# A change to a kernel

A Trainium2 kernel in raw Bass. Each change is traced through the code before it is run; then its result is given, and at the end why.

## The inputs

From the reference program:

~~~python
kernel_name = 'mk_gnn_preln_d4_gnn_r8_8a9d0d'
~~~

The reference program's inputs, by name, type and shape:

~~~text
x: float32 [6250, 128]
src: int32 [106250]
dst: int32 [106250]
edge_attr_128: float32 [106250, 128]
L0_gnn_g_token: float32 [1, 128]
L0_gnn_Wg_in_w: float32 [128, 128]
L0_gnn_Wg_in_b: float32 [128]
L0_gnn_ln1_g: float32 [128]
L0_gnn_ln1_b: float32 [128]
L0_gnn_eps: float32 []
L0_gnn_msg_w: float32 [128, 128]
L0_gnn_msg_b: float32 [128]
L0_gnn_lin_w: float32 [128, 128]
L0_gnn_lin_b: float32 [128]
L0_gnn_ln2_g: float32 [128]
L0_gnn_ln2_b: float32 [128]
L0_gnn_Wq: float32 [128, 64]
L0_gnn_Wk: float32 [128, 64]
L0_gnn_Wphi: float32 [64]
L0_gnn_Wy_w: float32 [128, 128]
L0_gnn_Wy_b: float32 [128]
L0_gnn_We_w: float32 [64, 128]
L0_gnn_We_b: float32 [128]
L0_gnn_ln3_g: float32 [128]
L0_gnn_ln3_b: float32 [128]
L0_gnn_ffn_w1: float32 [128, 256]
L0_gnn_ffn_b1: float32 [256]
L0_gnn_ffn_w2: float32 [256, 128]
L0_gnn_ffn_b2: float32 [128]
L1_gnn_u: float32 [64, 128]
L1_gnn_W0: float32 [128, 384]
L1_gnn_b0: float32 [128]
L1_gnn_W1: float32 [128, 128]
L1_gnn_b1: float32 [128]
L1_gnn_W2: float32 [128, 128]
L1_gnn_b2: float32 [128]
L1_gnn_g0: float32 [128]
L1_gnn_bt0: float32 [128]
L1_gnn_g1: float32 [128]
L1_gnn_bt1: float32 [128]
L1_gnn_g2: float32 [128]
L1_gnn_bt2: float32 [128]
L2_gnn_W_self: float32 [128, 128]
L2_gnn_W_inter: float32 [128, 128]
L3_gnn_W_msg: float32 [128, 128]
L3_gnn_b_msg: float32 [128]
L3_gnn_w_ih: float32 [384, 128]
L3_gnn_w_hh: float32 [384, 128]
L3_gnn_b_ih: float32 [384]
L3_gnn_b_hh: float32 [384]
L3_gnn_ln_gamma: float32 [128]
L3_gnn_ln_beta: float32 [128]
~~~

## The kernel

This version passes the check below. Parts that the changes do not touch are left out, as marked.

~~~python
import math
from contextlib import ExitStack
import concourse.bass as bass
from concourse import mybir
F32 = mybir.dt.float32
I32 = mybir.dt.int32
BF16 = mybir.dt.bfloat16
ALU = mybir.AluOpType
ACT = mybir.ActivationFunctionType
AX = mybir.AxisListType
P = 128
D = 128
N = 6250
E = 106250
NB = -(-N // P)
# ... lines 16 to 20 left out
EJ = E // P
ER = E - EJ * P
EC = EJ + 1
BT = 10
RING = 2 * BT
CHUNKS = -(-(E // P + NB) // RING) * RING
TURNS = CHUNKS // RING
BATCHES = CHUNKS // BT
BSTRIDE = 12
# ... lines 30 to 33 left out
PAY = D + 3
ROW = D + PAY
# ... lines 36 to 61 left out
for _n, _w in (("ident", P), ("strict", P), ("ones", P), ("iota", 2 * P), ("before", NB), ("upto", NB),
               ("blocks", NB), ("starts", NB), ("part", 1), ("gbase", P // 4)):
# ... lines 64 to 83 left out
def gnn_kernel(nc, x, src, dst, edge_attr, chunk_numbers, const, weights, rows, out):
    ctx = ExitStack()
    with ctx:
# ... lines 87 to 105 left out
        arena = sb("arena", [P, RING * ROW + 2 * (BT * P + 64) + BT * P + GB * KY + 2 * BT * ATTN + NB * ATTN])
        A_OH = RING * ROW
# ... lines 108 to 111 left out
        ring = arena[:, 0:A_OH].rearrange("p (k w) -> p k w", w=ROW)
# ... lines 113 to 118 left out
        onehot = oh_f[:, 0:RING * P].rearrange("p (k s) -> p k s", k=RING)
        identb = sb("identb", [P, P], BF16)
        meta_s = sb("meta_s", [P, CHUNKS + 2 * BT, 2])
# ... lines 122 to 126 left out
        ends = meta_s[:, 0:EC, :]
        blk_s = sb("blk_s", [1, BATCHES * BSTRIDE], I32)
# ... lines 129 to 155 left out
        ps = ctx.enter_context(nc.psum_tensor("ps", [P, 8 * 512], F32))
        def c_(n, lo=0, hi=None):
            a, w = CONST[n]
            return cst[:, a + lo:a + (w if hi is None else hi)]
# ... lines 160 to 165 left out
        def over(v, n):
            return v.unsqueeze(1).to_broadcast([P, n, v.shape[1]])
        def along(v, w):
            return v.unsqueeze(2).to_broadcast([P, v.shape[1], w])
# ... lines 170 to 227 left out
        HW_ = 3 * D + 2
        hspw = arena[:, A_OH:A_OH + NB * HW_ // 2].bitcast(BF16).rearrange("p (b w) -> p b w", w=HW_)
        hsp = hspw[:, :, 0:3 * D].rearrange("p b (s d) -> p b s d", d=D)
# ... lines 231 to 237 left out
        arows = [ring[:, 0:BT, :], ring[:, BT:RING, :], behind]
# ... lines 239 to 250 left out
        MCOL = 7 * 512
        iota_ps = ps[:, MCOL:MCOL + 2 * P]
# ... lines 253 to 263 left out
        names = ("k_counts k_sums pad_ready pos_ready "
                 "g_in g_out xn1_ready stored zeroed f_put dg_hot dg_mm w_T w_Tc d_wide b_hot b_ps b_ev hsp p_half d_free k_step k_cnt f_hot f_ps f_row f_idx f_done f_step added "
                 "t_mm t_ev n1_T n1_Tc n1_msg n1_t n1_lin n1_z n1_qky n1_q n1_ky ky_stored "
# ... lines 267 to 273 left out
        S = {n: sem(n) for n in names}
        s_pay = [sem(f"s_pay{i}") for i in range(2)]
        s_oh = [sem(f"s_oh{i}") for i in range(2)]
# ... lines 277 to 287 left out
        class Chain:
# ... lines 289 to 295 left out
            def loop(self, turn, per):
                self.turn, self.per, self.first = turn, per, self.n
            def end(self, turns):
                assert self.n - self.first == self.per, (self.n - self.first, self.per)
                self.turn = None
                self.n = self.first + self.per * turns
        block = ctx.enter_context(nc.Block())
        def hold(eng):
            eng.sem_inc(S["s_hold"], 1)
        SCAT_TURNS = EJ // RING
        SCAT_LEFT = EJ - SCAT_TURNS * RING
# ... lines 307 to 311 left out
        def columns_done(slot):
            return SCAT_TURNS + (slot <= SCAT_LEFT)
        def row_base(slot, n):
            if slot >= RING:
                uses = -(-(PADS - (slot - RING)) // BT) + (0 if n < 2 else len(range(2, BATCHES, ADEEP)))
# ... lines 317 to 320 left out
        def free(eng, n, bt, deep=2):
            eng.wait_ge(S["s_ps"], bt * BT + (PS0[n] + RING - (deep - 1) * BT))
        def product(n, bt, k):
            return bt * BT + (PS0[n] + RING + k + 1)
        IDX0 = [2 * SCAT_TURNS + 2]
# ... lines 326 to 332 left out
        def _(sp):
# ... lines 334 to 344 left out
            for h in range(2):
                sp.dma_start(ring[:, h * BT:(h + 1) * BT, D:2 * D], ea[:, h * BT:(h + 1) * BT, :])\
                    .then_inc(s_pay[h], 16)
# ... lines 348 to 350 left out
            with sp.Fori(1, SCAT_TURNS) as turn:
                for h in range(2):
                    for k in range(BT):
                        sp.wait_ge(s_row[h * BT + k], turn * 16)
                    sp.dma_start(ring[:, h * BT:(h + 1) * BT, D:2 * D],
                                 ea[:, bass.ds(turn * RING + h * BT, BT), :]).then_inc(s_pay[h], 16)
            for k in range(BT):
                sp.wait_ge(s_row[k], SCAT_TURNS * 16)
            sp.dma_start(ring[:, 0:BT, D:2 * D], ea[:, SCAT_TURNS * RING:EJ, :]).then_inc(s_pay[0], 16)
            sp.wait_ge(s_row[BT], SCAT_TURNS * 16)
            sp.dma_start(ring[0:ER, BT, D:2 * D], edge_attr[EJ * P:E, :]).then_inc(s_pay[1], 16)
# ... lines 362 to 368 left out
            with sp.Fori(0, TURNS) as turn:
                for h in range(2):
                    free(sp, 0, turn * 2 + h)
                    sp.dma_start(ring[:, h * BT:(h + 1) * BT, D:ROW],
                                 pl[:, bass.ds(turn * RING + h * BT, BT), :]).then_inc(s_pay[h], 16)
# ... lines 374 to 408 left out
        def _(pool):
            def batch(n, bt, lot, table, width, count=BT, deep=2):
                pool.wait_ge(S["s_idx"], bt + (IDX0[n] + 1))
                pool.wait_ge(S["s_ps"], bt * BT + (PS0[n] + RING - (deep - 1) * BT - BT // 2))
                hold(pool)
                for k in range(lot, lot + count):
                    if k == lot + BT // 2:
                        free(pool, n, bt, deep)
                        hold(pool)
                    to = ring[:, k, 0:width] if k < RING else arows[2][:, k - RING, 0:width]
# ... lines 419 to 421 left out
            def general(n, table, nodes_, at_least):
                w = pool.alloc_register(f"pool_wide{n}")
                pool.load([w], wide[0:1, 0:1])
                with pool.If_ne(w, 0):
                    pool.wait_ge(*at_least)
                    with pool.Fori(0, EC) as c:
                        pool.wait_ge(S["f_done"], c + (1 + EC * (n - 1)))
                        hold(pool)
                        pool.tensor_copy(idx[:, 0:1], nodes_[:, bass.ds(c, 1)]).then_inc(S["f_idx"], 1)
                        pool.wait_ge(S["f_idx"], c + (1 + EC * (n - 1)))
                        hold(pool)
                        pool.indirect_dma_start(
                            out=ring[:, 0, 0:D], out_offset=None, in_=table,
# ... lines 435 to 446 left out
            def meta(turn, h, count=BT):
                at_ = turn * RING + h * BT
                pool.tensor_copy(ring[:, h * BT:h * BT + count, 2 * D + 1:ROW], ends[:, bass.ds(at_, count), :])
                pool.tensor_copy(sidx[:, h * BT:h * BT + count], pos[:, bass.ds(at_, count)]).then_inc(S["s_idx"], 1)
            def scatter(turn, h, after=BT, first=False):
                pool.wait_ge(s_pay[h], turn * 16 + 16)
                pool.wait_ge(S["s_idx"], turn * 2 + h + 1)
                hold(pool)
                for k in range(BT):
                    if k == BT // 2:
# ... lines 457 to 459 left out
                        hold(pool)
                        meta(turn + h, 1 - h, after)
                    pool.indirect_dma_start(
                        out=payload,
                        out_offset=bass.IndirectOffsetOnAxis(ap=sidx[:, h * BT + k:h * BT + k + 1], axis=0),
                        in_=ring[:, h * BT + k, D:ROW], in_offset=None).then_inc(s_row[h * BT + k], 16)
# ... lines 466 to 472 left out
                        scatter(turn, h)
            turns(1, SEGS[1][0] // RING - 1)
            pool.wait_ge(S["pos_ready"], 2)
            turns(SEGS[1][0] // RING - 1, WTURN)
            pool.wait_ge(S["f_put"], 2)
            pool.wait_ge(S["stored"], 64)
            hold(pool)
            for g in range(GLO):
                pool.indirect_dma_start(
                    out=window(g).rearrange("p e w -> p (e w)"), out_offset=None, in_=fields,
                    in_offset=bass.IndirectOffsetOnAxis(ap=widx[0:NB, g:g + 1], axis=0)).then_inc(s_win, 16)
            turns(WTURN, SEGS[2][0] // RING - 1)
            pool.wait_ge(S["pos_ready"], 3)
            turns(SEGS[2][0] // RING - 1, SCAT_TURNS)
            scatter(SCAT_TURNS, 0, 1)
            pool.wait_ge(s_pay[1], SCAT_TURNS * 16 + 16)
            pool.wait_ge(S["s_idx"], 2 * SCAT_TURNS + 2)
            pool.indirect_dma_start(
                out=payload, out_offset=bass.IndirectOffsetOnAxis(ap=sidx[0:ER, BT:BT + 1], axis=0),
                in_=ring[0:ER, BT, D:ROW], in_offset=None).then_inc(s_row[BT], 16)
            pads(EARLY, PADS)
# ... lines 494 to 499 stand in the diff
            with pool.Fori(0, BATCHES // ADEEP) as turn:
                for h in range(ADEEP):
                    batch(1, turn * ADEEP + h, h * BT, ky_table, KY, deep=ADEEP)
            assert BATCHES % ADEEP == 1
            batch(1, BATCHES - 1, 0, ky_table, KY, deep=ADEEP)
            pool.wait_ge(S["n3_st"], 16 * NG + 16)
            pool.wait_ge(S["zeroed"], 3)
            general(2, h2_table, idx_d, (S["p_half"], 2 * PB + 2 * NB))
            pool.wait_ge(S["n4_st"], 16)
            pool.wait_ge(S["zeroed"], 4)
            general(3, h3_table, idx_d, (S["p_half"], 2 * PB + 4 * NB))
        @block.vector
        def _(dve):
            chain = Chain(dve, dve_step)
            v = nc.vector
            def bucket():
                dve.wait_ge(s_keys, 32)
                chain(v.tensor_scalar(hi_i, key_i, 7, None, ALU.arith_shift_right))
                chain(v.tensor_scalar(lo_i, key_i, P - 1, None, ALU.bitwise_and))
                v.tensor_copy(ends[:, :, 0], lo_i)
                v.tensor_copy(ends[:, :, 1], oth_i)
                chain(v.tensor_copy(hi, hi_i))
                chain(v.memset(pos, 0.0))
                a = CONST["blocks"][0]
                spare = (*spares, *spares, masks[0].bitcast(F32))
                dve.sem_inc(S["k_cnt"], 2)
                with dve.Fori(0, NB // 7) as b7:
                    for j in range(7):
                        dve.wait_ge(S["k_cnt"], b7 * 7 + (j + 1))
                        v.tensor_scalar(spare[j], hi, cst[:, bass.ds(b7 * 7 + (a + j), 1)], 0.0, ALU.is_equal, ALU.add,
                                        accum_out=cnt[:, bass.ds(b7 * 7 + j, 1)]).then_inc(S["k_cnt"], 1)
                dve.wait_ge(S["k_cnt"], NB + 2)
                v.memset(st[:, 0:1], 0.0).then_inc(S["k_counts"], 1)
                dve.wait_ge(S["k_sums"], 1)
                chain(v.tensor_scalar(chint[0:NB, 0:1], psC[0:NB, 0:1], float(P - 1), None, ALU.add))
                chain(v.tensor_scalar(chint[0:NB, 1:2], chint[0:NB, 0:1], 7, None, ALU.arith_shift_right))
                chain(v.tensor_scalar(chcol[0:NB, 0:1], chint[0:NB, 1:2], 1.0, None, ALU.max))
                v.tensor_scalar(chb[0:NB, :], c_("ones")[0:NB, :], chcol[0:NB, 0:1], float(P), ALU.mult, ALU.mult)\
                    .then_inc(S["k_counts"], 1)
                dve.wait_ge(S["k_sums"], 2)
                chain(v.tensor_scalar(tm1[:, :], psC[:, 64:64 + NB], 1.0, None, ALU.subtract))
                chain(v.tensor_copy(endt[:, :], psC[:, 128:128 + NB]))
                chain(v.tensor_copy(chcol[0:NB, 1:2], psC[0:NB, 256:257]))
                v.tensor_scalar(ge, chunks[0:NB, :], chcol[0:NB, 1:2], None, ALU.is_ge)\
                    .then_inc(S["k_counts"], 1)
                chain(v.tensor_scalar(tt[:, :], psC[:, 192:192 + NB], c_("part"), None, ALU.add))
                chain(v.tensor_tensor(cnt[:, :], tt[:, :], endt[:, :], ALU.is_ge))
                v.scalar_tensor_tensor(padidx[:, 0:NB], cnt[:, :], FAR, tt[:, :], ALU.mult, ALU.add)\
                    .then_inc(S["pad_ready"], 1)
                dve.wait_ge(S["k_sums"], 3)
                chain(v.tensor_scalar(
                    blk_s[0:1, :].rearrange("p (b s) -> p b s", s=BSTRIDE)[:, :, 0:BT],
                    psA[0:1, 0:CHUNKS].rearrange("p (b k) -> p b k", k=BT), float(NB - 1), None, ALU.min))
                chain(v.tensor_copy(hi_ps, hi))
                def ranks(n, lo, hi_):
                    w = hi_ - lo
                    mask = [m_[:, 0:w] for m_ in masks]
                    csum = [c__[:, 0:w] for c__ in csum_ps]
                    to = pos[:, lo:hi_]
                    base = n * SEGN
                    def block_mask(b, i):
                        return v.tensor_scalar(mask[i], hi_ps[:, lo:hi_], cst[:, bass.ds(b + a, 1)], None, ALU.is_equal)
                    def block_count(b, i):
                        return v.tensor_tensor_scan(csum[i], one_ps.to_broadcast([P, w]), mask[i], tm1[:, bass.ds(b, 1)],
                                                    ALU.mult, ALU.add)
                    def carry(b, i):
                        return v.tensor_copy(tm1[:, bass.ds(b, 1)], csum[i][:, w - 1:w])
                    chain(block_mask(0, 0))
                    chain(block_count(0, 0))
                    chain(block_mask(1, 1))
                    dve.sem_inc(S["k_step"], 4)
                    with dve.Fori(0, (NB - 1) // 3) as b3:
                        for j in range(1, 4):
                            b = b3 * 3 + j
# ... lines 574 to 586 left out
            def norm(turn, x3, z3, lo=0, n=GB, done=None):
                hold(dve)
# ... lines 589 to 591 left out
                hold(dve)
# ... lines 593 to 630 left out
            def degrees():
                def hot(bt, h, count=DB):
                    dve.wait_ge(S["dg_mm"], bt + 1)
                    v.tensor_tensor(hot_lo[h][:, 0:count, :], over(iota_ps[:, 0:GLO], count),
                                    along(dst_lo[:, bass.ds(bt * DB, count)], GLO), ALU.is_equal)
                    v.tensor_tensor(hot_hi[h][:, 0:count, :], over(iota_ps[:, 0:NB], count),
                                    along(dst_hi[:, bass.ds(bt * DB, count)], NB), ALU.is_equal)\
# ... lines 638 to 646 left out
                v.tensor_scalar(chb[0:NB, 0:GLO], c_("ones", 0, GLO)[0:NB, :], ps[0:NB, 512:513], None, ALU.mult)\
# ... lines 648 to 650 left out
            def windows():
                dve.wait_ge(s_win, 16 * GLO)
                for i, (lo, hi_) in enumerate(((0, FIRST), (FIRST, GLO))):
                    w = wins[i][:, :, :, 1]
                    v.tensor_tensor(w, w, c_("gbase", lo, hi_)[0:NB, :].unsqueeze(2).to_broadcast([NB, hi_ - lo, WIN]),
                                    ALU.subtract).then_inc(S["dg_hot"], 1)
                dve.wait_ge(S["w_Tc"], 4)
                chain(v.tensor_scalar(inside, fw2, 0.0, None, ALU.is_ge))
                chain(v.scalar_tensor_tensor(member, fw2, float(P), inside, ALU.is_lt, ALU.mult))
                v.reduce_sum(st[:, 24:25], member, AX.X).then_inc(S["dg_hot"], 1)
                dve.wait_ge(S["dg_mm"], DBATCH + 5)
                v.tensor_scalar(wide[:, :], ps[0:1, 640:641], float(E), None, ALU.is_lt).then_inc(S["d_wide"], 1)
            def adjacency():
                with dve.Fori(0, NB) as b:
                    for h in range(2):
                        dve.wait_ge(S["b_ps"], b * (2 * SETS) + (h + 1) * SETS)
                        at_ = b * GLO + h * HALF
                        v.tensor_tensor(bkey[h], over(iota_ps[:, 0:KEYS], HALF),
                                        along(fw1[:, bass.ds(at_, HALF)], KEYS), ALU.is_equal)
                        v.tensor_tensor(blo[h], over(iota_ps[:, 0:P], HALF),
                                        along(fw2[:, bass.ds(at_, HALF)], P), ALU.is_equal).then_inc(S["b_hot"], 1)
                dve.wait_ge(S["b_ps"], (2 * NB + 2) * SETS)
# ... lines 673 to 678 stand in the diff
            def split(h3, to, s1):
                chain(v.tensor_copy(to[:, :, 0, :], h3))
                chain(v.tensor_tensor(s1, h3, to[:, :, 0, :], ALU.subtract))
                chain(v.tensor_copy(to[:, :, 1, :], s1))
                return v.tensor_tensor(to[:, :, 2, :], s1, to[:, :, 1, :], ALU.subtract)
            def by_dst(n):
                def sums(i, turn):
                    b = turn * PB + i
                    dve.wait_ge(S["p_half"], b * 2 + (2 * PB + 2 + 2 * NB * (n - 2)))
                    a = acc_p[:, bass.ds(b, 1), 0:D].rearrange("p a d -> p (a d)")
                    if n == 2:
                        v.tensor_copy(dgi[:, bass.ds(b, 1)], ps[:, i * 512 + 3 * D:i * 512 + 3 * D + 1])
                    v.reduce_sum(a, ps[:, i * 512:i * 512 + 3 * D].rearrange("p (s d) -> p d s", d=D), AX.X)\
                        .then_inc(S["d_free"], 1)
                with dve.Fori(0, PTURNS) as turn:
                    for i in range(PB):
                        sums(i, turn)
                sums(0, PTURNS)
                dve.wait_ge(S["d_free"], PB + NB * (n - 1))
                w = dve.alloc_register(f"dve_wide{n}")
                dve.load([w], wide[0:1, 0:1])
                with dve.If_ne(w, 0):
                    if n == 2:
                        v.memset(dgi[:, :], 0.0)
                    v.memset(ring[:, 0, D:D + 1], 1.0)
                    v.memset(big[:, 0:(NB + 1) * SW], 0.0).then_inc(S["f_step"], 1)
                    dve.wait_ge(S["f_step"], FSTEP * (n - 1) + 1)
                    with dve.Fori(0, EC) as c:
                        with dve.Fori(0, NB) as b:
                            i = c * NB + b
                            v.tensor_tensor(st[:, 0:1], key_d[:, bass.ds(c, 1)], c_("starts")[:, bass.ds(b, 1)],
                                            ALU.subtract).then_inc(S["f_step"], 1)
                            dve.wait_ge(S["f_step"], i * 2 + (2 + FSTEP * (n - 1)))
                            v.tensor_scalar(onehot[:, 0, :], c_("iota", 0, P), st[:, 0:1], None, ALU.is_equal)\
# ... lines 713 to 720 left out
                v.memset(st[:, 3:4], 0.0).then_inc(S["added"], 1)
            def by_src():
                dve.wait_ge(S["t_ev"], TBANKS)
                w = dve.alloc_register("dve_wide1")
                dve.load([w], wide[0:1, 0:1])
                with dve.If_ne(w, 0):
# ... lines 727 to 730 left out
                    with dve.Fori(0, EC) as c:
                        with dve.Fori(0, NB) as b:
                            i = c * NB + b
                            v.tensor_tensor(st[:, 0:1], src_key[:, bass.ds(c, 1)], c_("starts")[:, bass.ds(b, 1)],
                                            ALU.subtract).then_inc(S["f_step"], 1)
                            dve.wait_ge(S["f_step"], i * 2 + 2)
                            v.tensor_scalar(onehot[:, 0, :], c_("iota", 0, P), st[:, 0:1], None, ALU.is_equal)\
# ... lines 738 to 743 left out
                v.memset(st[:, 3:4], 0.0).then_inc(S["added"], 1)
# ... lines 745 to 749 left out
            v.memset(meta_s[:, CHUNKS:CHUNKS + 2 * BT, :], 0.0)
            chain(v.memset(one_ps, 1.0))
            v.memset(padrow[:, D + 1:D + 2], LOW).then_inc(S["pad_ready"], 1)
            chain(v.memset(ring[:, :, 2 * D:2 * D + 1], 1.0))
            dve.wait_ge(s_const, 32)
            v.tensor_copy(identb[:, :], c_("ident"))
            chain(v.tensor_copy(iota_ps, c_("iota")))
# ... lines 757 to 760 left out
            with dve.Fori(0, NG) as t:
                chain.loop(t, 5)
# ... lines 763 to 765 left out
            chain.end(NG)
            v.reduce_sum(early[2][:, 0:D], hst[:, :, :].rearrange("p b d -> p d b"), AX.X).then_inc(S["g_in"], 1)
            dve.wait_ge(S["g_out"], 1)
            chain(v.scalar_tensor_tensor(col[:, 0:1], psC[:, 0:1], 1.0 / N, w_("g_token"), ALU.mult, ALU.add))
            v.tensor_scalar(chb[:, :], c_("ones"), col[:, 0:1], None, ALU.mult).then_inc(S["g_in"], 1)
            dve.wait_ge(S["g_out"], 2)
            chain(v.tensor_tensor(early[2][:, 0:D], psC[:, 64:64 + D], r_("Wg_b"), ALU.add))
            chain(v.tensor_tensor(hst[:, :, :], hst[:, :, :], over(early[2][:, 0:D], NB), ALU.add))
            with dve.Fori(0, NG) as t:
                chain.loop(t, 5)
                xg = xn1[:, bass.ds(t * GB, GB), :]
                norm(t + NG, hst[:, bass.ds(t * GB, GB), :], g3(early[0]))
                chain(v.tensor_tensor(g3(early[1]), g3(early[0]), over(r_("ln1_g"), GB), ALU.mult))
                v.tensor_tensor(xg, g3(early[1]), over(r_("ln1_b"), GB), ALU.add).then_inc(S["xn1_ready"], 1)
            chain.end(NG)
            windows()
            adjacency()
            for t in range(NG):
                split(xn1[:, t * GB:(t + 1) * GB, :], hsp[:, t * GB:(t + 1) * GB, :, :], g3(aggT[:, 0:GW]))\
                    .then_inc(S["hsp"], 1)
                dve.wait_ge(S["hsp"], t + 1)
            by_src()
            dve.wait_ge(S["t_mm"], 2 * NB)
# ... lines 789 to 800 stand in the diff
                    dve.wait_ge(S["s_ps"], product(0, bt, k))
# ... lines 802 to 821 stand in the diff
                chain.loop(t, 14)
                T = temps
                for q in range(2):
                    chain(v.tensor_tensor(c3(T[3], q), over(r_("msg_b"), size(q)), along(deg[:, at(t, q)], D), ALU.mult))
                    dve.wait_ge(S["n1_msg"], t * 2 + (q + 1))
                    chain(v.scalar_tensor_tensor(c3(T[2], q), xn1[:, at(t, q), :], col[:, 1:2],
                                                 c3(psC, q), ALU.mult, ALU.add))
                    v.tensor_tensor(cols(T[2], q), cols(T[2], q), cols(T[3], q), ALU.add).then_inc(S["n1_t"], 1)
                for q in range(2):
                    dve.wait_ge(S["n1_lin"], t * 2 + (q + 3))
                    chain(v.tensor_tensor(c3(T[3], q), c3(psC, q), over(r_("lin_b"), size(q)), ALU.add))
                    hg = hst[:, at(t, q), :]
                    chain(v.scalar_tensor_tensor(hg, c3(T[3], q), 0.0, hg, ALU.max, ALU.add))
                    norm(t * 2 + (2 * NG + q), hg, c3(T[4], q), HALVES[q][0], size(q), "n1_z")
                for q in range(2):
                    lo, hi_ = HALVES[q]
                    dve.wait_ge(S["n1_q"], t * 2 + (q + 3))
                    dve.wait_ge(S["ky_stored"], t * 16 + 16)
                    pq = psB[:, lo * HID:hi_ * HID].rearrange("p (b d) -> p b d", d=HID)
                    v.tensor_copy(kyt[:, lo:hi_, 0:ATTN], pq[:, :, ATTN:2 * ATTN])
                    v.tensor_tensor(kyt[:, lo:hi_, ATTN:KY], pq[:, :, 2 * ATTN:HID], over(r_("Wy_b"), size(q)), ALU.add)\
                        .then_inc(S["n1_ky"], 1)
            chain.end(NG)
            dve.wait_ge(S["n1_q"], 2 * NG + 2)
            chain(v.memset(behind[:, :, D + 2 * ATTN:D + 2 * ATTN + 1], 1.0))
            chain(v.memset(ring[:, :, D + 2 * ATTN:D + 2 * ATTN + 1], 1.0))
# ... lines 848 to 850 left out
            def a_hot(bt, h):
                free(dve, 1, bt, ADEEP)
                for k in range(BT):
                    ins = v.tensor_scalar(abit[h][:, k, :], c_("iota", 0, P), meta_s[:, bass.ds(bt * BT + k, 1), 0], None,
                                          ALU.is_equal)
                ins.then_inc(S["a_hot"], 1)
            def a_args(bt, h, use):
                for k in range(h * BT, (h + 1) * BT):
                    dve.wait_ge(s_row[k], use * 16 + (16 + row_base(k, 1)))
# ... lines 860 to 862 left out
            def a_scores(bt, h):
                dve.wait_ge(S["a_e"], bt + 1)
                chain(v.tensor_tensor(pr, arows[h][:, :, KY:KY + ATTN], over(r_("phi"), BT), ALU.mult))
                chain(v.reduce_sum(sc[:, :], pr, AX.X))
                chain(v.scalar_tensor_tensor(sc[:, :], meta_s[:, bass.ds(bt * BT, BT), 0], 0.0, sc[:, :],
# ... lines 868 to 873 left out
            def a_sums(bt, h, bs, pairs):
                for k in range(2 * pairs.start, 2 * pairs.stop):
                    dve.wait_ge(S["s_ps"], product(1, bt, k | 1))
                    dve.wait_ge(S["a_free"], bt * BT + (2 * APAIRS + k))
                    a = acc_a[:, bass.ds(bs[k], 1), :].rearrange("p a d -> p (a d)")
                    p = ps[:, pair_at(h, k):pair_at(h, k) + AGW]
                    if k == 0:
                        v.tensor_copy(mblk[:, bass.ds(bs[0], BT)], mb[:, h:h + 1].to_broadcast([P, BT]))
# ... lines 882 to 891 left out
            with dve.Fori(0, BATCHES // ADEEP) as turn:
                chain.loop(turn, ADEEP * 4)
                for h in range(ADEEP):
                    bt, h1, h2 = turn * ADEEP + h, (h + 1) % ADEEP, (h + 2) % ADEEP
                    bs = blocks(blk_s, bt)
# ... lines 897 to 899 left out
                    a_sums(bt, h, bs, range(0, 1))
                    a_max(bt + 1)
                    a_sums(bt, h, bs, range(1, BT // 2))
            chain.end(BATCHES // ADEEP)
            bs = blocks(blk_s, BATCHES - 1)
            a_sums(BATCHES - 1, 0, bs, range(0, BT // 2))
# ... lines 906 to 914 left out
            with dve.Fori(0, NG) as t:
                chain.loop(t, 4 + 2 * (5 + 3) + 2 * (4 + 4))
# ... lines 917 to 922 left out
                for q in range(2):
                    lo, hi_ = HALVES[q]
                    g, hg = at(t, q), hst[:, at(t, q), :]
                    chain(v.tensor_tensor(c3(T[3], q), over(r_("We_b"), size(q)), along(acc_a[:, g, AGW - 1], D), ALU.mult))
# ... lines 927 to 929 left out
                    chain(v.tensor_tensor(c3(T[2], q), c3(T[2], q), along(st[:, 48 + lo:48 + hi_], D), ALU.mult))
                    chain(v.tensor_tensor(hg, hg, c3(T[2], q), ALU.add))
                    norm(t * 4 + (4 * NG + q), hg, c3(T[4], q), lo, size(q), "n2_z")
                for q in range(2):
                    lo, hi_ = HALVES[q]
                    g, hg = at(t, q), hst[:, at(t, q), :]
                    v.tensor_tensor(c3(T[7], q), att3[:, g, 0:D], along(tt[:, g], D), ALU.mult)
                    dve.wait_ge(S["n2_ffn"], t * 2 + (q + 1))
                    chain(v.tensor_tensor(c3(T[2], q), c3(psA, q), over(r_("ffn_b2"), size(q)), ALU.add))
# ... lines 939 to 945 left out
            chain.end(NG)
# ... lines 947 to 970 left out
            with dve.Fori(0, NG) as t:
                chain.loop(t, 10)
# ... lines 973 to 980 left out
                v.tensor_tensor(g3(T[4]), hg, along(outn[:, gs], D), ALU.mult).then_inc(S["n3_hs"], 1)
                dve.wait_ge(S["n3_hs"], t + 2)
                chain(split(g3(T[4]), hsp[:, gs, :, :], g3(T[3])))
            chain.end(NG)
            v.memset(hspw[:, :, 3 * D:3 * D + 1], 1.0).then_inc(S["hsp"], 1)
# ... lines 986 to 992 left out
            with dve.Fori(0, NG) as t:
                chain.loop(t, 2 * (3 + 4))
# ... lines 995 to 998 left out
                for q in range(2):
# ... lines 1000 to 1003 left out
                    chain(v.tensor_tensor(c3(T[7], q), c3(psB, q), along(inn[:, g], D), ALU.mult))
# ... lines 1005 to 1008 left out
            chain.end(NG)
# ... lines 1010 to 1021 left out
            chain(v.tensor_tensor(xs, xs, over(r_("beta"), NB), ALU.add))
# ... lines 1023 to 1044 left out
            def finish(t, q):
                dve.wait_ge(S["n5_hnT"], t * 2 + q + 3)
                norm(t * 2 + (11 * NG + q), c3(psA, q), c3(T[6], q), HALVES[q][0], size(q))
                chain(v.tensor_tensor(c3(T[6], q), c3(T[6], q), over(r_("gamma"), size(q)), ALU.mult))
# ... lines 1049 to 1064 left out
        def _(act):
            chain = Chain(act, act_step)
            a = nc.scalar
            def copy(out_, in_):
                return a.activation(out_, in_, ACT.Copy)
# ... lines 1070 to 1092 left out
            for r in range(4):
                act.wait_ge(S["w_T"], r + 1)
                for i, f in enumerate((fw1, fw2)):
                    bank = (2 + r % 2 * 2 + i) * 512
                    ins = copy(f.rearrange("p (h g) -> p g h", g=GLO)[:, r * RG:(r + 1) * RG, :],
                               ps[:, bank:bank + RG * NB].rearrange("p (g h) -> p g h", h=NB))
                ins.then_inc(S["w_Tc"], 1)
            def evict(turn, i):
                b = turn * 2 + i
                to = stage[i].rearrange("p (h g d) -> p g h d", h=NB, d=GD)
                for n in range(2 * SETS):
# ... lines 1104 to 1107 left out
                    copy(to[:, n * SETG:(n + 1) * SETG, :, :],
# ... lines 1109 to 1115 left out
                    evict(turn, i)
            evict(NB // 2, 0)
            def turned_load(i):
                r, b = divmod(i, NB)
                lo = sum(HP[:r]) * P
                if i >= PB:
                    act.wait_ge(S["t_mm"], i - PB + 1)
                a.dma_start_transpose(turned[i % PB][:, 0:HP[r] * P].rearrange("p (h s) -> p h s", s=P),
                                      atab[b:b + 1, :, lo:lo + HP[r] * P].rearrange("b p c -> (b p) c"))\
                    .then_inc(s_piece[i % PB], 16)
            def turned_out(r):
                act.wait_ge(S["t_mm"], (r + 1) * NB)
                first = sum(HP[:r]) * P
                for lo in range(0, HP[r] * P, 512):
                    hi_ = min(lo + 512, HP[r] * P)
                    copy(aggT[:, first + lo:first + hi_], ps[:, lo:hi_]).then_inc(S["t_ev"], 1)
            for i in range(2):
                act.wait_ge(s_stage[i], 16 + 16 * (NB // 2 + (i < NB % 2)))
            for i in range(NB + PB - 1):
                turned_load(i)
            turned_out(0)
            for i in range(NB + PB - 1, 2 * NB):
                turned_load(i)
            turned_out(1)
            act.wait_ge(S["added"], 1)
            act.wait_ge(S["s_free"], BANKS + CHUNKS)
            with act.Fori(0, NG) as t:
                T = temps
                for q in range(2):
                    copy(cols(T[1], q), aggT[:, bass.ds(t * GW + HALVES[q][0] * P, size(q) * P)])\
                        .then_inc(S["n1_Tc"], 1)
                for q in range(2):
                    act.wait_ge(S["n1_T"], t * 4 + (q + 1))
                    copy(cols(T[0], q), cols(psA, q)).then_inc(S["n1_Tc"], 1)
                stds(t * 2 + 2 * NG)
                for q in range(2):
                    act.wait_ge(S["n1_T"], t * 4 + (q + 3))
                    a.activation(cols(T[1], q), cols(psA, q), ACT.Identity, bias=w_("ln2_b"), scale=w_("ln2_g"))\
                        .then_inc(S["n1_Tc"], 1)
                for q in range(2):
                    lo, hi_ = HALVES[q]
                    act.wait_ge(S["n1_qky"], t * 2 + (q + 1))
                    pq = psB[:, lo * HID:hi_ * HID].rearrange("p (b d) -> p b d", d=HID)
                    copy(qst[:, at(t, q), :], pq[:, :, 0:ATTN]).then_inc(S["n1_q"], 1)
            act.wait_ge(S["zeroed"], 1)
            def a_turned(bt):
                act.wait_ge(S["a_T"], bt + 1)
                act.wait_ge(S["a_q"], bt)
                copy(onehotT[:, :], psT).then_inc(S["a_Tc"], 1)
# ... lines 1165 to 1167 left out
            def a_weights(bt, h):
                act.wait_ge(S["a_mb"], bt + 1)
                chain(copy(mb[:, h:h + 1], ps[:, MCOL + P:MCOL + P + 1]))
                chain(a.activation(mb[:, 3 + h:4 + h], mb[:, h:h + 1], ACT.Copy, scale=-1.0))
                before = (h - 1) % ADEEP
                a.activation(mb[:, 6 + h:7 + h], mb[:, before:before + 1], ACT.Exp, bias=mb[:, 3 + h:4 + h])
                chain(a.activation(wexp[:, :], sc[:, :], ACT.Exp, bias=mb[:, 3 + h:4 + h]))
            def a_weighted(bt, h):
                for k in range(BT):
                    if 2 * k >= BT:
                        act.wait_ge(S["a_w"], bt * BT + (2 * k - 9))
                    a.activation(ahot[h][:, k, :], abit[h][:, k, :], ACT.Copy, scale=wexp[:, k:k + 1])\
                        .then_inc(S["a_w"], 1)
            def a_index(bt, h):
                copy(idx[:, h * BT:(h + 1) * BT], meta_s[:, bass.ds(bt * BT, BT), 1]).then_inc(S["s_idx"], 1)
# ... lines 1183 to 1189 left out
            with act.Fori(0, BATCHES // ADEEP) as turn:
                chain.loop(turn, ADEEP * 3)
# ... lines 1192 to 1198 left out
            chain.end(BATCHES // ADEEP)
# ... lines 1200 to 1204 left out
            with act.Fori(0, NG) as t:
                T = temps
                act.wait_ge(S["n2_o0"], t * 2 + 2)
                for q in range(2):
                    lo, hi_ = HALVES[q]
                    ue = T[0][:, lo * ATTN:hi_ * ATTN].rearrange("p (b d) -> p b d", d=ATTN)
                    copy(ue, acc_a[:, at(t, q), D:D + ATTN]).then_inc(S["n2_ue"], 1)
                for q in range(2):
                    act.wait_ge(S["n2_T"], t * 6 + (q + 1))
                    copy(cols(T[1][0:ATTN, :], q), cols(psA[0:ATTN, :], q)).then_inc(S["n2_Tc"], 1)
                stds(t * 4 + 4 * NG)
                for q in range(2):
                    act.wait_ge(S["n2_T"], t * 6 + (q + 3))
                    a.activation(cols(T[1], q), cols(psA, q), ACT.Identity, bias=w_("ln3_b"), scale=w_("ln3_g"))\
                        .then_inc(S["n2_Tc"], 1)
                for q in range(2):
                    act.wait_ge(S["n2_hid"], t * 2 + (q + 1))
                    for k in range(2):
                        ins = a.activation(cols(T[5 + k], q), cols(psB[:, 1024 * k:], q), ACT.Relu,
                                           bias=w_("ffn_b1", k, k + 1))
                    ins.then_inc(S["n2_relu"], 1)
                stds(t * 4 + (4 * NG + 2))
                for q in range(2):
                    act.wait_ge(S["n2_T"], t * 6 + (q + 5))
                    copy(cols(T[0], q), cols(psA, q))
                    copy(cols(T[1], q), cols(psC, q)).then_inc(S["n2_Tc"], 1)
                for q in range(2):
                    act.wait_ge(S["n2_o0"], t * 2 + (q + 3))
                    a.activation(h_f[:, bass.ds(t * GW + HALVES[q][0] * P, size(q) * P)], cols(psB, q), ACT.Relu,
                                 bias=col[:, 2:3]).then_inc(S["n2_r0"], 1)
            rooted(2)
            for i in (1, 2):
                with act.Fori(0, NG) as t:
                    act.wait_ge(S["l1_mm"], t + 1 + NG * (i - 1))
                    a.activation(big[:, bass.ds(t * GW + (i - 1) * NP, GW)], psB[:, 0:GW], ACT.Relu,
                                 bias=col[:, 10 + i:11 + i]).then_inc(S["l1_relu"], 1)
                rooted(2 + i)
            act.wait_ge(S["bn_ac"], 3)
            with act.Fori(0, NG) as t:
                act.wait_ge(S["n3_T"], t + 1)
                a.activation(temps[0], big[:, bass.ds(t * GW + NP, GW)], ACT.Identity, bias=col[:, 9:10],
                             scale=col[:, 8:9]).then_inc(S["n3_o"], 1)
                std(t + 8 * NG)
            act.wait_ge(S["added"], 2)
            rooted(5)
            with act.Fori(0, NG) as t:
                T = temps
                for q in range(2):
                    act.wait_ge(S["n4_mm"], t * 2 + (q + 1))
                    copy(c3(T[0], q), acc_p[:, at(t, q), 0:D])
                    copy(c3(T[3], q), hst[:, at(t, q), :]).then_inc(S["n4_in"], 1)
                for i, (to, bank) in enumerate(((1, psA), (6, psC), (5, psA))):
                    for q in range(2):
                        act.wait_ge(S["n4_T"], t * 6 + (2 * i + q + 1))
                        copy(cols(T[to], q), cols(bank, q)).then_inc(S["n4_Tc"], 1)
# ... lines 1260 to 1262 left out
            def turned_sums(t):
                for q in range(2):
# ... lines 1265 to 1267 left out
                    copy(cols(sums_t, q), cols(psB[:, 1024:], q)).then_inc(S["n5_sTc"], 1)
            turned_sums(0)
            for t in range(NG):
                for q in range(2):
# ... lines 1272 to 1274 left out
                    a.activation(cols(T[0], q), cols(psB[:, 1024:], q), ACT.Identity, bias=col[:, 3:4])
                    copy(cols(T[1], q), cols(psC, q)).then_inc(S["n5_Tc"], 1)
                if t:
                    stds((t - 1) * 2 + 11 * NG)
                for q in range(2):
                    act.wait_ge(S["n5_rz"], t * 2 + q + 1)
                    for k in range(2):
                        ins = a.activation(cols(T[4 + k], q), cols(psB[:, 1024 * k:], q), ACT.Tanh, scale=0.5,
                                           bias=col[:, 24 + k:25 + k])
                    ins.then_inc(S["n5_rza"], 1)
                for q in range(2):
                    act.wait_ge(S["n5_npre"], t * 2 + q + 1)
                    a.activation(cols(T[0], q), cols(T[6], q), ACT.Tanh, bias=w_("b_ih", 2, 3)).then_inc(S["n5_n"], 1)
# ... lines 1288 to 1291 left out
        def _(pe):
            m = nc.tensor
            ident = c_("ident")
# ... lines 1295 to 1311 left out
            def bucket():
                pe.wait_ge(S["k_counts"], 1)
                m.matmul(psC[0:NB, 0:1], cnt[:, :], c_("ones", 0, 1), start=True, stop=True)\
# ... lines 1315 to 1317 left out
                before, upto = c_("before")[0:NB, :], c_("upto")[0:NB, :]
                m.matmul(psC[:, 64:64 + NB], ch, before, start=True, stop=False)
                m.matmul(psC[:, 64:64 + NB], c_("strict"), cnt[:, :], start=False, stop=True)
                m.matmul(psC[:, 128:128 + NB], ch, upto, start=True, stop=True)
                m.matmul(psC[:, 192:192 + NB], ch, before, start=True, stop=False)
                m.matmul(psC[:, 192:192 + NB], c_("ones"), cnt[:, :], start=False, stop=True)
                m.matmul(psC[0:NB, 256:257], upto, chcol[0:NB, 0:1], start=True, stop=True).then_inc(S["k_sums"], 1)
                pe.wait_ge(S["k_counts"], 3)
                for lo in range(0, CHUNKS, 512):
                    hi_ = min(lo + 512, CHUNKS)
                    ins = m.matmul(psA[0:1, lo:hi_], c_("ones", 0, 1)[0:NB, :], ge[:, lo:hi_], start=True, stop=True)
                ins.then_inc(S["k_sums"], 1)
            regs = [pe.alloc_register(f"pe_blk{k}") for k in range(BT)]
            def degrees():
# ... lines 1332 to 1346 left out
                m.matmul(ps[0:NB, 512:513], group_n, c_("ones", 0, 1)[0:GLO, :], start=True, stop=True).then_inc(S["dg_mm"], 1)
                pe.wait_ge(S["dg_hot"], DBATCH + 2)
                starts = ps[0:NB, 576:576 + GLO]
                m.matmul(starts, group_n, c_("strict", 0, GLO)[0:GLO, :], start=True, stop=False)
                m.matmul(starts, c_("before")[0:NB, :], chb[0:NB, 0:GLO], start=False, stop=True)\
                    .then_inc(S["dg_mm"], 1)
            def windows():
# ... lines 1354 to 1364 left out
                m.matmul(ps[0:1, 640:641], st[:, 24:25], c_("ones", 0, 1), start=True, stop=True)\
# ... lines 1366 to 1378 left out
            def by_dst(n):
                def product(i, turn):
# ... lines 1381 to 1383 left out
                    for q in range(2):
                        for h in range(HP[q]):
                            k = h + q * HP[0]
                            w = 3 * D + (n == 2)
                            ins = m.matmul(ps[:, i * 512:i * 512 + w], pieces[i][q][:, h, :], hspw[:, k, 0:w],
# ... lines 1389 to 1395 left out
                w = pe.alloc_register(f"pe_wide{n}")
                pe.load([w], wide[0:1, 0:1])
                with pe.If_ne(w, 0):
                    with pe.Fori(0, EC) as c:
                        pe.wait_ge(S["f_row"], c * 16 + (16 + 16 * EC * (n - 1)))
                        hold(pe)
                        with pe.Fori(0, NB) as b:
                            pe.wait_ge(S["f_hot"], c * NB + b + (1 + NB * EC * (n - 1)))
                            m.matmul(ps[:, 0:D + 1], onehot[:, 0, :], ring[:, 0, 0:D + 1], start=True, stop=True)\
                                .then_inc(S["f_ps"], 1)
            def by_src():
                pe.wait_ge(S["b_ev"], NB * 2 * SETS + 2)
                for r in range(2):
                    for b in range(NB):
                        i = r * NB + b
                        if r == 0 and b % GB == 0:
                            pe.wait_ge(S["hsp"], b // GB + 1)
                        pe.wait_ge(s_piece[i % PB], 16 * (i // PB + 1))
                        for s_ in range(3):
                            for lo in range(0, HP[r] * P, 512):
                                hi_ = min(lo + 512, HP[r] * P)
                                if r == 1 and b == 0 and s_ == 0:
                                    pe.wait_ge(S["t_ev"], lo // 512 + 1)
                                ins = m.matmul(ps[:, lo:hi_], hsp[:, b, s_, :], turned[i % PB][:, lo:hi_],
                                               start=b == 0 and s_ == 0, stop=b == NB - 1 and s_ == 2)
                        ins.then_inc(S["t_mm"], 1)
                pe.wait_ge(S["d_wide"], 1)
                w = pe.alloc_register("pe_wide1")
                pe.load([w], wide[0:1, 0:1])
                with pe.If_ne(w, 0):
                    pe.wait_ge(S["t_ev"], TBANKS)
                    with pe.Fori(0, EC) as c:
                        pe.wait_ge(S["f_row"], c * 16 + 16)
                        hold(pe)
                        with pe.Fori(0, NB) as b:
# ... lines 1431 to 1437 stand in the diff
            opened(pe, ("b_ps",), 2 * SETS)
            opened(pe, ("p_half",), 2 * PB)
            pe.sem_inc(S["s_ps"], RING)
            pe.wait_ge(s_const, 32)
            bucket()
            degrees()
            pe.wait_ge(S["g_in"], 1)
            m.matmul(psC[:, 0:1], early[2][:, 0:D], c_("ones", 0, 1), start=True, stop=True).then_inc(S["g_out"], 1)
            pe.wait_ge(S["g_in"], 2)
            m.matmul(psC[:, 64:64 + D], chb[:, :], w_("Wg"), start=True, stop=True).then_inc(S["g_out"], 1)
            windows()
            adjacency()
            by_src()
            with pe.Fori(0, TURNS) as turn:
                for h in range(2):
                    pe.wait_ge(s_oh[h], turn + 1)
                    pe.wait_ge(s_pay[h], turn * 16 + 16 + 16 * (SCAT_TURNS + 1))
                    for k in range(BT):
                        slot = h * BT + k
                        pe.wait_ge(S["s_free"], turn * RING + (slot + 1))
# ... lines 1458 to 1464 stand in the diff
                    pe.wait_ge(S["n1_Tc"], t * 6 + (q + 1))
                    nodes(psC, [(T[1], w_("msg"))], q).then_inc(S["n1_msg"], 1)
                for q in range(2):
                    pe.wait_ge(S["n1_t"], t * 2 + (q + 1))
                    turnT(T[2], psA, q).then_inc(S["n1_T"], 1)
                for q in range(2):
                    pe.wait_ge(S["n1_Tc"], t * 6 + (q + 3))
                    nodes(psC, [(T[0], w_("lin"))], q).then_inc(S["n1_lin"], 1)
                for q in range(2):
                    pe.wait_ge(S["n1_z"], t * 2 + (q + 1))
                    turnT(T[4], psA, q).then_inc(S["n1_T"], 1)
                for q in range(2):
                    pe.wait_ge(S["n1_Tc"], t * 6 + (q + 5))
                    pe.wait_ge(S["n1_q"], t * 2 + (q + 1))
                    pe.wait_ge(S["n1_ky"], t * 2 + (q + 1))
                    nodes(psB, [(T[1], w_("qky"))], q, HID, HID).then_inc(S["n1_qky"], 1)
            pe.wait_ge(S["n1_q"], 2 * NG + 2)
            pe.wait_ge(S["n1_ky"], 2 * NG + 2)
            def a_turn(bt, h):
                pe.wait_ge(S["a_hot"], bt + 1)
                pe.wait_ge(S["a_Tc"], bt)
                for k in range(BT):
                    ins = m.transpose(psT[:, k * P:(k + 1) * P], abit[h][:, k, :], identb[:, :])
                ins.then_inc(S["a_T"], 1)
            def a_q(bt):
                pe.load(regs, blk_s[0:1, bass.ds(bt * BSTRIDE, BT)])
                bs = [pe.snap(r, min_val=0, max_val=NB - 1) for r in regs]
                pe.wait_ge(S["a_Tc"], bt + 1)
                pe.wait_ge(S["a_z"], bt)
                for k in range(BT):
                    q = qst[:, bass.ds(bs[k], 1), :].rearrange("p a d -> p (a d)")
# ... lines 1496 to 1501 left out
            def a_maxb(bt):
                pe.wait_ge(S["a_mr"], bt + 1)
                m.matmul(ps[:, MCOL + P:MCOL + P + 1], c_("ones")[0:1, :], mrun[0:1, 0:1], start=True, stop=True)\
# ... lines 1505 to 1517 left out
            with pe.Fori(0, BATCHES // ADEEP) as turn:
# ... lines 1519 to 1528 left out
            a_products(BATCHES - 1, 0, range(0, 5))
            pe.wait_ge(S["a_free"], 2 * APAIRS + CHUNKS)
            m.matmul(psC[:, 0:1], w_("W0", 2 * D, 3 * D), w_("u"), start=True, stop=True).then_inc(S["n2_sce"], 1)
            with pe.Fori(0, NG) as t:
                T = temps
                for q in range(2):
                    pe.wait_ge(S["n2_ue"], t * 2 + (q + 1))
                    hold(pe)
# ... lines 1537 to 1596 left out
            m.matmul(psC[:, 0:1], chb[:, :], c_("ones", 0, 1), start=True, stop=False)
            m.matmul(psC[:, 0:1], hst[0:LAST, NB - 1, :], c_("ones", 0, 1)[0:LAST, :], start=False, stop=True)\
# ... lines 1599 to 1618 left out
            pe.wait_ge(S["added"], 3)
# ... lines 1620 to 1644 left out
def _constants(np):
# ... lines 1646 to 1650 left out
    put("strict", np.triu(np.ones((P, P)), 1))
    put("ones", np.ones((P, P)))
    put("iota", np.tile(np.arange(2 * P), (P, 1)))
    put("before", np.triu(np.ones((NB, NB)), 1))
    put("upto", np.triu(np.ones((NB, NB))))
    put("blocks", np.tile(np.arange(NB), (P, 1)))
# ... lines 1657 to 1725 left out
~~~

## The check

Each version is built for the chip and then run in the instruction-level simulator with its race detector on. The run must end, and the outputs must be finite and agree with the reference within bounds. A version can fail by a data race, a semaphore race, a deadlock, NaN or inf, wrong values, a read of memory that it has not written, or a refusal by the build. The simulator fills memory that was never written with NaN and refuses most reads of bytes that still belong to an earlier tile.

## Change 1, to the kernel above

~~~diff
--- before.py
+++ after.py
@@ -494,6 +494,17 @@
             pool.wait_ge(S["stored"], 80)
             pool.wait_ge(S["d_wide"], 1)
             general(1, xn_table, dst_at, (S["f_step"], 1))
+            pool.wait_ge(S["t_mm"], 2 * NB)
+            pool.wait_ge(S["added"], 1)
+            with pool.Fori(0, TURNS) as turn:
+                for h in range(2):
+                    bt, lot = turn * 2 + h, slice(h * BT, (h + 1) * BT)
+                    free(pool, 0, bt)
+                    pool.wait_ge(s_pay[h], turn * 16 + 16 + 16 * (SCAT_TURNS + 1))
+                    hold(pool)
+                    pool.tensor_copy(meta_s[:, bass.ds(bt * BT, BT), :], ring[:, lot, 2 * D + 1:ROW])
+                    pool.tensor_tensor(onehot[:, lot, :], over(c_("iota", 0, P), BT),
+                                       along(ring[:, lot, 2 * D + 1], P), ALU.is_equal).then_inc(s_oh[h], 1)
             pool.wait_ge(S["ky_stored"], 16 * NG + 16)
             pool.wait_ge(S["n1_q"], 2 * NG + 2)
             pool.wait_ge(S["zeroed"], 1)
@@ -673,6 +684,7 @@
                 for i in range(2):
                     dve.wait_ge(s_stage[i], 16 + 16 * (NB // 2 + (i < NB % 2)))
             regs = [dve.alloc_register(f"dve_blk{k}") for k in range(BT)]
+            pair = regs + [dve.alloc_register(f"dve_pair{k}") for k in range(BSTRIDE)]
             def blocks(table, bt, count=BT):
                 dve.load(regs[:count], table[0:1, bass.ds(bt * BSTRIDE, count)])
                 return [dve.snap(r, min_val=0, max_val=NB - 1) for r in regs[:count]]
@@ -789,12 +801,6 @@
             chain(v.memset(att[:, :], 0.0))
             chain(v.tensor_scalar(col[:, 1:2], r_("eps"), 1.0, None, ALU.add))
             dve.sem_inc(S["s_free"], BANKS)
-            def p_hot(bt, h, use):
-                dve.wait_ge(s_pay[h], use * 16 + 16 + 16 * (SCAT_TURNS + 1))
-                lot = slice(h * BT, (h + 1) * BT)
-                chain(v.tensor_copy(meta_s[:, bass.ds(bt * BT, BT), :], ring[:, lot, 2 * D + 1:ROW]))
-                v.tensor_tensor(onehot[:, lot, :], over(iota_ps[:, 0:P], BT),
-                                along(meta_s[:, bass.ds(bt * BT, BT), 0], P), ALU.is_equal).then_inc(s_oh[h], 1)
             def p_sums(bt, h, bs, chunks_):
                 for k in chunks_:
                     bank = (1 + (h * BT + k) % BANKS) * 512
@@ -802,20 +808,11 @@
                     dve.wait_ge(S["s_free"], bt * BT + (BANKS + k))
                     a = att3[:, bass.ds(bs[k], 1), :].rearrange("p a d -> p (a d)")
                     v.tensor_tensor(a, a, ps[:, bank:bank + SW], ALU.add).then_inc(S["s_free"], 1)
-            p_hot(0, 0, 0)
-            with dve.Fori(0, TURNS - 1) as turn:
-                chain.loop(turn, 2)
+            with dve.Fori(0, TURNS) as turn:
+                dve.load(pair, blk_s[0:1, bass.ds(turn * 2 * BSTRIDE, BSTRIDE + BT)])
                 for h in range(2):
-                    bt = turn * 2 + h
-                    bs = blocks(blk_s, bt)
-                    p_sums(bt, h, bs, range(0, BT // 2))
-                    p_hot(bt + 1, 1 - h, turn + h)
-                    p_sums(bt, h, bs, range(BT // 2, BT))
-            chain.end(TURNS - 1)
-            p_hot(BATCHES - 1, 1, TURNS - 1)
-            for h in range(2):
-                bt = BATCHES - 2 + h
-                p_sums(bt, h, blocks(blk_s, bt), range(0, BT))
+                    bs = [dve.snap(r, min_val=0, max_val=NB - 1) for r in pair[h * BSTRIDE:h * BSTRIDE + BT]]
+                    p_sums(turn * 2 + h, h, bs, range(0, BT))
             dve.wait_ge(S["s_free"], BANKS + CHUNKS)
             chain(v.tensor_copy(deg[:, :], att3[:, :, D]))
             with dve.Fori(0, NG) as t:
@@ -1431,7 +1428,6 @@
                             pe.wait_ge(S["f_hot"], c * NB + b + 1)
                             m.matmul(ps[:, 0:P], ring[:, 0, 0:D], onehot[:, 0, :], start=True, stop=True)\
                                 .then_inc(S["f_ps"], 1)
-            filler = hspw[:, NB - 2, 0:2 * D]
             opened(pe, PE_OPEN)
             opened(pe, ("n3_T",), 1)
             opened(pe, ("dg_mm",))
@@ -1458,7 +1454,6 @@
                         bank = (1 + slot % BANKS) * 512
                         m.matmul(ps[:, bank:bank + SW], onehot[:, slot, :], ring[:, slot, D:D + SW],
                                  start=True, stop=True).then_inc(S["s_ps"], 1)
-                        m.matmul(ps[:, 0:2 * D], identb[:, :], filler, start=True, stop=True)
             with pe.Fori(0, NG) as t:
                 T = temps
                 for q in range(2):
~~~

### Trace

1. The hunks, in order.
 - Pool: after `general(1, ...)`, two waits (`t_mm`, `added`) and a loop of 44 turns by 2 halves that writes `meta_s` and `onehot`, reads `ring` and `cst`, waits on `s_ps` and `s_pay[h]`, and increments `s_oh[h]`.
 - DVE: 12 more registers, in a list `pair`.
 - DVE: `p_hot` goes.
 - DVE: the sums loop becomes one `Fori(0, TURNS)` with a single load of 22 words of `blk_s`. Its `chain` bookkeeping goes.
 - PE: the name `filler` goes.
 - PE: the filler matmul into `ps[:, 0:2*D]` goes.

2. Constants. NB = 49, EJ = 830, EC = 831. CHUNKS = ceil(879/20)*20 = 880, TURNS = 44, BATCHES = 88, SCAT_TURNS = 41.

3. Do the `s_pay` targets fit? SP increments each half once before its loop, 40 times in `Fori(1, 41)` and once after, so 42*16 = 672 = 16*(SCAT_TURNS+1). Payload turn 0 brings 688, which is what Pool and PE wait for. Turn 43 needs 43*16+688 = 1376, after 44 payload loads. The counts agree.

4. Can SP's next increment of `s_pay[h]` come before Pool's wait? The load for bt=2 waits `free(sp, 0, 2)`, which is `s_ps` at PS0[0]+30, batch 0's ten products after the opening RING=20. Those products follow `pe.wait_ge(s_oh[h], turn + 1)`, and Pool makes that increment after its own `s_pay` wait. The increment is ordered behind both waits, so no semaphore race arises there.

5. The same chain protects the bytes. Pool reads `ring[:, lot, 2*D+1:ROW]` before `s_oh`, PE multiplies after it, and SP overwrites only after the products. For `onehot`, Pool at bt=2 waits for `s_ps` = PS0[0]+30, so slots 0..9 are free. At bt=3 the target is 40 for slots 10..19, and at bt=87 it is 880, so batch 85 has finished.

6. Does the single increment on the `tensor_tensor` cover the preceding `tensor_copy` into `meta_s`? The Trainium skill's GPSIMD page says that a core starts instruction N+1 only when it has finished its share of N, and that completion needs all eight cores. Completion of the second therefore covers the first. Its warning concerns reads of another core's partitions; here the comparison reads `ring` directly, which the copy does not write, and both work within a partition.

7. Who owned the `onehot` bytes before? `hspw` begins at `arena[:, A_OH]`, and the layout lines for `oh_f` are left out, so overlap has to be assumed. PE's last reads of `hsp` in `by_src` increment `t_mm` to 98, and Pool waits for 2*NB = 98. DVE's writes in `split` and in the wide fallback precede `v.memset(st[:, 3:4], 0.0).then_inc(S["added"], 1)`, and Pool waits for that too. The old `p_hot` ran after the same `t_mm` wait and after memsets of `att` and `col`, which are accumulators live alongside the one-hot. Nothing needed is lost.

8. Is `cst` loaded as far as Pool knows? DVE waits `s_const` at 32 and later increments `added`. That orders the constants before Pool's read of `c_("iota", 0, P)`. Both operands of the Pool instruction are SBUF; the old one used `iota_ps` in PSUM, which Pool cannot touch, and the new one avoids it.

9. Readers of `meta_s`. Earlier ones include Pool's `meta`, whose last `s_idx` increment Pool has waited for. Later ones are DVE `a_hot` and `a_scores`, and ACT `a_index`. DVE sees Pool's writes through `s_oh`, PE and `s_ps`. ACT waits `s_free` at BANKS+CHUNKS, which follows all 880 sums. Columns 880..899 keep DVE's zeros.

10. Deadlock? Pool bt=0 asks `s_ps` for PS0[0]+10, and PE opened with 20. `t_mm` and `added` come from PE, ACT and DVE work that needs Pool only for the windows and `general(1)`, both earlier in Pool's stream. PE slot 0 needs `s_oh[0]` = 1, `s_pay[0]` = 688 and `s_free` = 1, opened by BANKS. DVE's sum 0 needs product 0. In a middle turn, 20, Pool bt=40 needs PS0[0]+410, which is products up to batch 38, and PE can produce those. The later `ky_stored` wait depends on the node loop after all batches, and Pool's new loop stands before it. No cycle.

11. The sums. `s_free` at BANKS+bt*10+k means that all earlier sums have completed, so repeated blocks accumulate safely. Dropping `chain.loop(turn, 2)` and its `end` removes exactly the calls it counted; the remaining chain numbers are relative to `self.n`. The `deg` copy still waits BANKS+CHUNKS. DVE's lost wait on `s_pay` is replaced by PE's own before the products, so the later `memset` into `ring` stays ordered.

12. The load. 10+12 = 22 registers match `BSTRIDE + BT` = 22. Turn t reads words 24t..24t+21, and turn 43 ends at 1054 of 1056. Half 0 takes registers 0..9, and half 1 takes 12..21, matching batch 2t+1 at 24t+12. The values are right.

13. Do words 10 and 11 of each pair hold anything? The printed writer of `blk_s` covers `[:, :, 0:BT]` only. Any initialisation could only be in lines left out. The two registers are loaded and never snapped or used, so an unwritten word cannot reach an address or an output. Whether the bare register load is refused is not settled by the printed code. The register limit for 22 held registers plus snaps is not stated by the Trainium skill either.

14. The filler. Its destination is bank 0, columns 0..255, and no printed line reads that result. Removing it takes away no increment, as `s_ps` sits on the product. `filler` has no other printed user.

15. Weighing. Ordering, counts and indices of the moved one-hot close. The riskiest new access is Pool's write of `onehot` over former `hsp` bytes, closed by `pool.wait_ge(S["t_mm"], 2 * NB)` together with the `added` wait. What remains is the load across two padding words and register pressure, neither with a demonstrated failure. The forecast is a pass.

Verdict before the run: it passes the check (chance of passing: 69 in 100).

### Result

The version was refused by the build.

~~~text
AssertionError: tensor_tensor on nc.gpsimd: is_equal with in0 dt.float32, in1 dt.float32 and out dt.float32 has no Pool-engine datapath: with a floating-point out the Pool engine runs only pow, or add, subtract and mult on floating-point inputs (neuron-cc: NCC_IBIR766 "the Pool engine only supports pow/add/subtract/mult for float TensorTensor", or NCC_IXCG966 / NCC_IXCG083 when in0 is a 32- or 64-bit integer); use nc.vector.tensor_tensor
  line 1718, in kernel: gnn_kernel(nc, *args, out)
  line 408, in gnn_kernel: @block.gpsimd
  line 506, in _: pool.tensor_tensor(onehot[:, lot, :], over(c_("iota", 0, P), BT),
~~~

## Trying a fix

The message refuses the `pool.tensor_tensor` at line 506: `is_equal` with in0, in1 and out float32 has no datapath on the Pool engine, where a floating-point output allows only pow, or add, subtract and mult. The change set this off by moving the DVE comparison of `p_hot` to Pool and keeping the two-tensor form. Each chunk's key is one value per partition, so the two-tensor form is not needed: `tensor_scalar` can compare the 128 iota columns with `ring[:, k, 2 * D + 1:2 * D + 2]`. A repair that keeps the move must write the same 10 one-hot chunks per half on Pool and increment `s_oh[h]` once. Going back to `nc.vector` would undo the move. The printed DVE lines of `a_hot` already use this scalar form. No other printed Pool line compares tensors.

~~~diff
--- before.py
+++ after.py
@@ -504,6 +504,8 @@
                     hold(pool)
                     pool.tensor_copy(meta_s[:, bass.ds(bt * BT, BT), :], ring[:, lot, 2 * D + 1:ROW])
-                    pool.tensor_tensor(onehot[:, lot, :], over(c_("iota", 0, P), BT),
-                                       along(ring[:, lot, 2 * D + 1], P), ALU.is_equal).then_inc(s_oh[h], 1)
+                    for k in range(h * BT, (h + 1) * BT):
+                        ins = pool.tensor_scalar(onehot[:, k, :], c_("iota", 0, P),
+                                                 ring[:, k, 2 * D + 1:2 * D + 2], None, ALU.is_equal)
+                    ins.then_inc(s_oh[h], 1)
             pool.wait_ge(S["ky_stored"], 16 * NG + 16)
             pool.wait_ge(S["n1_q"], 2 * NG + 2)
~~~

The refused two-tensor comparison is gone, and ten scalar comparisons write the same values, with `s_oh[h]` still raised once per half by the last. The waits before them are unchanged. The risks are that Pool also refuses `is_equal` in the scalar form, and that the refusal hid a second fault: the DVE load of 22 words takes in padding words 10 and 11 of `blk_s`, for which no writer is printed. A pass is somewhat more likely than not. Chance of passing: 60 in 100.

The patched version read memory that it had not written, or went out of bounds.

~~~text
RuntimeError: Attempt to read data for sbuf tensor blk_s (id: 20) accessed memory that's partially uninitialized
~~~

### A second try, on top of the first

The run shows that the first fault is gone: the build accepts the scalar comparisons on Pool, and a fault that the refusal hid now shows. The message names `blk_s`, read partly uninitialized. The DVE writer fills `[:, :, 0:BT]` of each group of `BSTRIDE` = 12 words, so words 10 and 11 of a group hold nothing. The change's `dve.load(pair, ...)` reads `BSTRIDE + BT` = 22 words from 24t, and so takes in words 24t+10 and 24t+11. That the two registers are never snapped does not help, since the read itself is refused. A repair can fetch both batches before the sums and skip the padding: two loads of 10 words, at 24t and 24t+12. Filling the padding would add a write that nothing needs. The printed loads in `blocks` and `a_q` take only `BT` words.

~~~diff
--- before.py
+++ after.py
@@ -687,5 +687,5 @@
                     dve.wait_ge(s_stage[i], 16 + 16 * (NB // 2 + (i < NB % 2)))
             regs = [dve.alloc_register(f"dve_blk{k}") for k in range(BT)]
-            pair = regs + [dve.alloc_register(f"dve_pair{k}") for k in range(BSTRIDE)]
+            pair = regs + [dve.alloc_register(f"dve_pair{k}") for k in range(BT)]
             def blocks(table, bt, count=BT):
                 dve.load(regs[:count], table[0:1, bass.ds(bt * BSTRIDE, count)])
@@ -812,7 +812,8 @@
                     v.tensor_tensor(a, a, ps[:, bank:bank + SW], ALU.add).then_inc(S["s_free"], 1)
             with dve.Fori(0, TURNS) as turn:
-                dve.load(pair, blk_s[0:1, bass.ds(turn * 2 * BSTRIDE, BSTRIDE + BT)])
                 for h in range(2):
-                    bs = [dve.snap(r, min_val=0, max_val=NB - 1) for r in pair[h * BSTRIDE:h * BSTRIDE + BT]]
+                    dve.load(pair[h * BT:(h + 1) * BT], blk_s[0:1, bass.ds((turn * 2 + h) * BSTRIDE, BT)])
+                for h in range(2):
+                    bs = [dve.snap(r, min_val=0, max_val=NB - 1) for r in pair[h * BT:(h + 1) * BT]]
                     p_sums(turn * 2 + h, h, bs, range(0, BT))
             dve.wait_ge(S["s_free"], BANKS + CHUNKS)
~~~

Each load now reads ten written words: the last, for batch 87, starts at 1044 and ends at 1053 of 1056. Registers 0 to 9 serve half 0 and 10 to 19 serve half 1, two registers fewer than before. What remains is a race in the moved one-hot that neither earlier run reached, in bytes whose layout is left out. The counts and waits traced for it close, so a pass is likely. Chance of passing: 76 in 100.

The patched version passed the check.

The run confirms both edits together: the build accepts the scalar `is_equal` on Pool, and the loads no longer touch unwritten words; the patched version was not run on a chip. The patch cures both faults and adds no wait. The second edit removes a read whose two padding values nothing used, so it changes no address and no output. The one-hot stays on Pool and the register loads stay ahead of both halves' sums. It gives up the single comparison over ten chunks and the single load per turn.

## Why change 1 failed

The deciding rule is the build's, given in its message: what Pool's two-tensor instruction may compute depends on the operation and the types together. The order of events plays no part in that refusal. Before the change `p_hot` made the comparison with `v.tensor_tensor` on the Vector engine.

The second rule is the check's: every word that a register load reads must have been written, whether or not its register is used. Before the change the loads of `blk_s` for these sums went through `blocks`, which stopped at `BT` words.

On a chip. The build refuses this version, so no program exists and nothing reaches a chip.

The trace in hindsight. Step 8 stopped short: what it states of the memory space holds, but it does not ask about the operation. It quoted `c_("iota", 0, P)`, checked that "Both operands of the Pool instruction are SBUF", and stopped there. The operation and types were assumed to be legal for the engine, though the line moved `ALU.is_equal` from `v.tensor_tensor` to `pool.tensor_tensor` on float data. That was enough to ask whether Pool has this comparison for float32.

Step 13 found the second fault's place and left it open: it saw that the printed writer of `blk_s` skips words 10 and 11, and argued that unused registers do no harm. That argument protects addresses and outputs, but the check also fails a read of memory that was not written. Step 15 then gave the doubt too little weight. Step 7 also misdescribes `col`: the printed line before `p_hot` writes `col[:, 1:2]` with `tensor_scalar`, as one plus `eps`, and is neither a memset nor the start of an accumulator. Neither fault turns on that.

The `s_pay` counts in step 3, the `s_ps` targets in steps 5 and 10 and the load arithmetic in step 12 recount correctly.

To carry over. When an elementwise instruction moves from the Vector engine to Pool, check the ALU operation together with the input and output types, as well as the memory space: a float32 `is_equal` in `tensor_tensor` is refused on Pool. When two loads are merged into one, check that the words between them were written, even if their registers are never used.
